# A change to a kernel

A Trainium2 kernel in Tile for eight cores. Each change is traced through the code before it is run; then its result is given, and at the end why.

## The inputs

From the reference program:

~~~python
kernel_name = 'mk_sandwich_d1_jaxref_r8_4f4f7a'
_drawn_inputs = setup_float32
def setup_float32(seed: int=0):
    np.random.seed(seed)
    _w = jnp.asarray
    def _L0_attn_setup():
        import jax, jax.numpy as jnp
        import numpy as np
        B, S, D = (4, 128, 128)
        H, M = (16, 64)
        HD = D // H
        key = jax.random.key(0)
        ks = jax.random.split(key, 8)
        return {'query': jax.random.normal(ks[0], (B, S, D), dtype=jnp.float32), 'w_qkv': jax.random.normal(ks[1], (3 * D, D), dtype=jnp.float32) * D ** (-0.5), 'b_qkv': jax.random.normal(ks[2], (3 * D,), dtype=jnp.float32) * 0.02, 'w_out': jax.random.normal(ks[3], (D, D), dtype=jnp.float32) * D ** (-0.5), 'b_out': jax.random.normal(ks[4], (D,), dtype=jnp.float32) * 0.02, 'freq_q': jax.random.normal(ks[5], (H, M, HD), dtype=jnp.float32), 'freq_k': jax.random.normal(ks[6], (H, M, HD), dtype=jnp.float32), 'freq_v': jax.random.normal(ks[7], (H, M, HD), dtype=jnp.float32)}
    _L0_attn_in = _L0_attn_setup()
    def _L0_ffn_setup():
        import jax, jax.numpy as jnp
        import numpy as np
        B, S, H, F, E, K = (2, 128, 128, 256, 8, 2)
        key = jax.random.key(0)
        ks = jax.random.split(key, 5)
        scale_h = 1.0 / np.sqrt(H)
        scale_f = 1.0 / np.sqrt(F)
        return {'inputs': jax.random.normal(ks[0], (B, S, H), dtype=jnp.float32), 'router_w': jax.random.normal(ks[1], (H, E), dtype=jnp.float32) * scale_h, 'w1': jax.random.normal(ks[2], (E, H, F), dtype=jnp.float32) * scale_h, 'w3': jax.random.normal(ks[3], (E, H, F), dtype=jnp.float32) * scale_h, 'w2': jax.random.normal(ks[4], (E, F, H), dtype=jnp.float32) * scale_f}
    _L0_ffn_in = _L0_ffn_setup()
    _d = {'L0_attn_query': _L0_attn_in['query'], 'L0_attn_w_qkv': _L0_attn_in['w_qkv'], 'L0_attn_b_qkv': _L0_attn_in['b_qkv'], 'L0_attn_w_out': _L0_attn_in['w_out'], 'L0_attn_b_out': _L0_attn_in['b_out'], 'L0_attn_freq_q': _L0_attn_in['freq_q'], 'L0_attn_freq_k': _L0_attn_in['freq_k'], 'L0_attn_freq_v': _L0_attn_in['freq_v'], 'L0_ffn_router_w': _L0_ffn_in['router_w'], 'L0_ffn_w1': _L0_ffn_in['w1'], 'L0_ffn_w3': _L0_ffn_in['w3'], 'L0_ffn_w2': _L0_ffn_in['w2']}
    _x0 = _d['L0_attn_query']
    _d['L0_attn_query'] = jax.random.normal(jax.random.fold_in(jax.random.key(0), 1), (8, 512, 128), dtype=_x0.dtype)
    del _x0
    return _d
def setup_float32(seed=0):
    import zlib
    import numpy as np
    out = dict(_drawn_inputs(seed))
    spreads = {}
    factors = {'L0_attn_b_out': 3.857}
    for name, (base, spread) in spreads.items():
        noise = np.random.default_rng([zlib.crc32(name.encode()), seed]).standard_normal(out[name].shape)
        drawn = base * np.exp(spread * noise) if base else spread * noise
        out[name] = jnp.asarray(drawn.astype(out[name].dtype))
    for name, factor in factors.items():
        out[name] = (out[name] * factor).astype(out[name].dtype)
    return out
def setup_inputs():
    return {k: jnp.asarray(v).astype(jnp.bfloat16) for k, v in setup_float32(0).items()}
~~~

## The kernel

This version passes the check below.

~~~python
from contextlib import ExitStack
import numpy as np
import ml_dtypes
from concourse import mybir
from concourse.libnrt import (
    PhysicalAddress,
    get_dma_mask_from_physical,
    logical_to_physical_core_id,
)
F32 = mybir.dt.float32
BF16 = mybir.dt.bfloat16
ALU = mybir.AluOpType
ACTF = mybir.ActivationFunctionType
AX = mybir.AxisListType
POOL = mybir.EngineType.Pool
SP = mybir.EngineType.SP
S, D, H, M, HD, E, FF = 512, 128, 16, 64, 8, 8, 256
EPS = 1e-5
def input_shard_spec():
    return {"L0_attn_query": (("core_a", "core_b", "hbm"), None, None)}
def _constants():
    t = np.arange(S)
    f = np.arange(M)
    ang = 2.0 * np.pi * ((t[:, None] * f[None, :]) % S) / S
    dft = np.concatenate([np.cos(ang), np.sin(ang)], axis=1)
    dft_p = dft.reshape(128, 4, 128)
    inv = np.ascontiguousarray(dft_p.transpose(2, 1, 0)).reshape(128, 512)
    blk = (np.arange(128)[:, None] // HD == np.arange(128)[None, :] // HD).astype(np.float32)
    c16 = np.concatenate([np.eye(128), np.eye(128) - 1.0 / 128], axis=1).astype(ml_dtypes.bfloat16)
    return (dft_p.reshape(128, 512).astype(np.float32), blk, inv.astype(np.float32),
            inv.astype(ml_dtypes.bfloat16), c16)
def kernel(tc, ins, outs):
    nc = tc.nc
    V, A, P, PE, SY = nc.vector, nc.scalar, nc.gpsimd, nc.tensor, nc.sync
    x_d = ins["L0_attn_query"]
    out_d = outs[0]
    np_dft, np_blk, np_d32, np_d16, np_c16 = _constants()
    dft_d = nc.inline_tensor(np_dft, name="k_dft")
    blk_d = nc.inline_tensor(np_blk, name="k_blk")
    d32_d = nc.inline_tensor(np_d32, name="k_d32")
    d16_d = nc.inline_tensor(np_d16, name="k_d16")
    c16_d = nc.inline_tensor(np_c16, name="k_c16")
    with (
        tc.sbuf_pool(name="sb", bufs=1) as sb,
        tc.sbuf_pool(name="work", bufs=4) as wk,
        tc.psum_pool(name="ps", bufs=1) as ps,
    ):
        _n = [0]
        def T(shape, dt=F32, name=None):
            _n[0] += 1
            return sb.tile(list(shape), dt, name=name or f"t{_n[0]}")
        def PS(tag):
            _n[0] += 1
            return ps.tile([128, 512], F32, name=f"p{_n[0]}", tag=tag, bufs=2)
        recv = T([128, 8, 4, 128], BF16, "recv")
        with tc.manual_schedule(), ExitStack() as stack:
            _body(tc, nc, ins, x_d, out_d, dft_d, blk_d, d32_d, d16_d, c16_d, T, PS, wk, recv, stack)
def _body(tc, nc, ins, x_d, out_d, dft_d, blk_d, d32_d, d16_d, c16_d, T, PS, wk, recv, stack):
    V, A, P, PE, SY = nc.vector, nc.scalar, nc.gpsimd, nc.tensor, nc.sync
    x = T([128, 4, 128], BF16, "x")
    SY.dma_start(out=x[:], in_=x_d[0].rearrange("(p c) d -> p c d", c=4))
    dft = T([128, 4, 128], F32, "dft")
    SY.dma_start(out=dft[:], in_=dft_d[:, :].rearrange("p (c f) -> p c f", c=4))
    c16 = T([128, 256], BF16, "c16")
    SY.dma_start(out=c16[:], in_=c16_d[:, :])
    wq = T([128, 3, 128], BF16, "wq")
    SY.dma_start(out=wq[:], in_=ins["L0_attn_w_qkv"][:, :].rearrange("(j o) d -> o j d", j=3))
    frv = T([128, 128], BF16, "frv")
    P.memset(frv[64:128], 0.0)
    combs = [T([128, 144], BF16, f"comb{h}") for h in range(2)]
    for h in range(2):
        P.memset(combs[h][:], 0.0)
    bq = T([128, 384], BF16, "bq")
    P.memset(bq[:], 0.0)
    fr = T([128, 128], BF16, "fr")
    P.dma_start(out=fr[0:64].rearrange("m (h d) -> m h d", h=H), in_=ins["L0_attn_freq_q"][:, :, :].rearrange("h m d -> m h d"))
    P.dma_start(out=fr[64:128].rearrange("m (h d) -> m h d", h=H), in_=ins["L0_attn_freq_k"][:, :, :].rearrange("h m d -> m h d"))
    P.dma_start(out=frv[0:64].rearrange("m (h d) -> m h d", h=H), in_=ins["L0_attn_freq_v"][:, :, :].rearrange("h m d -> m h d"))
    SY.dma_start(out=bq[0:1, :], in_=ins["L0_attn_b_qkv"][:].rearrange("(a p) -> a p", a=1))
    blk = T([128, 128], F32, "blk")
    SY.dma_start(out=blk[:], in_=blk_d[:, :])
    w1 = T([128, E, FF], BF16, "w1")
    w3 = T([128, E, FF], BF16, "w3")
    w2 = T([128, E, 2, 128], BF16, "w2")
    def load_w2(h):
        SY.dma_start(out=w2[:, 4 * h:4 * h + 4], in_=ins["L0_ffn_w2"][4 * h:4 * h + 4, :, :].rearrange("e (p g) h -> p e g h", g=2))
    load_w2(0)
    wo = T([128, 128], BF16, "wo")
    SY.dma_start(out=wo[:], in_=ins["L0_attn_w_out"][:, :])
    rw = T([128, 8], BF16, "rw")
    SY.dma_start(out=rw[:], in_=ins["L0_ffn_router_w"][:, :])
    bo = T([128, 128], BF16, "bo")
    V.memset(bo[:], 0.0)
    SY.dma_start(out=bo[:, 0:1], in_=ins["L0_attn_b_out"][:].rearrange("(p a) -> p a", a=1))
    load_w2(1)
    d16 = T([128, 4, 128], BF16, "d16")
    SY.dma_start(out=d16[:], in_=d16_d[:, :].rearrange("p (c f) -> p c f", c=4))
    d32 = T([128, 4, 128], F32, "d32")
    SY.dma_start(out=d32[:], in_=d32_d[:, :].rearrange("p (c f) -> p c f", c=4))
    SY.dma_start(out=w1[:], in_=ins["L0_ffn_w1"][:, :, :].rearrange("e h f -> h e f"))
    SY.dma_start(out=w3[:], in_=ins["L0_ffn_w3"][:, :, :].rearrange("e h f -> h e f"))
    ident, center = c16[:, 0:128], c16[:, 128:256]
    A.preload_act_table(ACTF.Abs_reciprocal_sqrt)
    wz = T([128, 512], BF16, "wz")
    V.memset(wz[:], 0.0)
    epst = T([128, 1], F32, "epst")
    V.memset(epst[:], EPS)
    mhalf = T([128, 4], F32, "mhalf")
    V.memset(mhalf[:], -0.5)
    prod = T([128, 2, 66], F32, "prod")
    V.memset(prod[:], 0.0)
    V.memset(prod[:, 0, 65:66], float(np.log(S - M)) / HD)
    e512 = T([128, 128], BF16, "e512")
    V.memset(e512[:], 0.0)
    V.memset(e512[0:1, 0:1], 512.0)
    def warm(n, cols=512, tag="c"):
        t = PS(tag)
        for _ in range(n):
            PE.matmul(t[:, 0:cols], wz[:, 0:128], wz[:, 0:cols], start=True, stop=True)
    warm(7)
    junk = T([128, 4, 128], BF16, "junk")
    stat = T([128, 4, 2], F32, "stat")
    stat3 = T([128, 4], F32, "stat3")
    mean, var1 = stat[:, :, 0], stat[:, :, 1]
    bst = T([128, 3, 6], F32, "bst")
    q3 = T([128, 1], F32, "q3")
    nm3 = T([128, 1], F32, "nm3")
    A.activation(junk[:, 3], x[:, 3], ACTF.Identity, scale=1.0 / 128, accum_out=stat3[:, 0:1])
    A.activation(junk[:, 3], x[:, 3], ACTF.Square, scale=128.0 ** -0.5, accum_out=q3[:])
    V.bn_stats(bst[:, 0], x[:, 0])
    V.bn_stats(bst[:, 1], x[:, 1])
    V.bn_aggr(stat[:, 0], bst[:, 0])
    V.bn_aggr(stat[:, 1], bst[:, 1])
    V.bn_stats(bst[:, 2], x[:, 2])
    V.scalar_tensor_tensor(nm3[:], stat3[:, 0:1], -1.0, stat3[:, 0:1], ALU.mult, ALU.mult)
    V.bn_aggr(stat3[:, 2:4], bst[:, 2])
    V.tensor_tensor(stat3[:, 1:2], q3[:], nm3[:], ALU.add)
    r1 = T([128, 2], F32, "r1")
    r1b = T([128, 2], F32, "r1b")
    A.activation(r1[:], stat[:, 0:2, 1], ACTF.Abs_reciprocal_sqrt, bias=epst[:])
    A.activation(r1b[:], stat3[:].rearrange("p (c k) -> p c k", k=2)[:, :, 1], ACTF.Abs_reciprocal_sqrt, bias=epst[:])
    A.preload_act_table(ACTF.Exp)
    xh = T([128, 4, 128], F32, "xh")
    V.tensor_scalar(xh[:, 0], x[:, 0], mean[:, 0:1], r1[:, 0:1], ALU.subtract, ALU.mult)
    V.tensor_scalar(xh[:, 1], x[:, 1], mean[:, 1:2], r1[:, 1:2], ALU.subtract, ALU.mult)
    P.tensor_scalar(xh[:, 3], x[:, 3], stat3[:, 0:1], r1b[:, 0:1], ALU.subtract, ALU.mult)
    V.tensor_scalar(xh[:, 2], x[:, 2], stat3[:, 2:3], r1b[:, 1:2], ALU.subtract, ALU.mult)
    V.tensor_copy(stat[:, 2], stat3[:, 2:4])
    V.tensor_copy(stat[:, 3], stat3[:, 0:2])
    xc = T([128, 4, 128], F32, "xc")
    P.tensor_tensor(xc[:], x[:], mean.unsqueeze(2).to_broadcast([128, 4, 128]), ALU.subtract)
    hident = T([128, 128], BF16, "hident")
    P.tensor_scalar(hident[:], ident, 0.5, None, ALU.mult)
    wt_ps, wt2_ps = PS("g"), PS("c")
    xf_ps = PS("u")
    for c in range(3):
        PE.matmul(xf_ps[:, 0:128], xh[:, c], dft[:, c], start=(c == 0), stop=False)
    PE.matmul(wt_ps[:, 128:256], wq[:, 1], ident, start=True, stop=True)
    PE.matmul(xf_ps[:, 0:128], xh[:, 3], dft[:, 3], start=False, stop=True)
    for j in (0, 2):
        PE.matmul(wt2_ps[:, j * 128:(j + 1) * 128], wq[:, j], ident, start=True, stop=True)
    f_ps = PS("g")
    PE.matmul(f_ps[:, 0:128], fr[:], ident, start=True, stop=True)
    wt = T([128, 384], F32, "wt")
    for j in (1, 0, 2):
        A.copy(wt[:, j * 128:(j + 1) * 128], (wt_ps if j == 1 else wt2_ps)[:, j * 128:(j + 1) * 128])
    xf = T([128, 128], F32, "xf")
    V.tensor_copy(xf[:], xf_ps[:, 0:128])
    def a_c(c):
        return a_ps[min(c, 2)][:, 128 if c == 3 else 0:][:, 0:128]
    w2s = T([128, 16], F32, "w2s")
    w2mf = T([128, 16], F32, "w2mf")
    w2c = T([128, E, 2, 128], BF16, "w2c")
    w2f = w2[:].rearrange("p e g h -> p (e g) h")
    w2cf = w2c[:].rearrange("p e g h -> p (e g) h")
    w2h = T([128, 8, 64], F32, "w2h")
    w2q = T([128, 8, 32], F32, "w2q")
    w2o = T([128, 16, 16], F32, "w2o")
    def w2fold(a):
        P.tensor_tensor(w2h[:], w2f[:, a:a + 8, 0:64], w2f[:, a:a + 8, 64:128], ALU.add)
        P.tensor_tensor(w2q[:], w2h[:, :, 0:32], w2h[:, :, 32:64], ALU.add)
        P.tensor_tensor(w2o[:, a:a + 8], w2q[:, :, 0:16], w2q[:, :, 16:32], ALU.add)
    def w2sum(a):
        V.reduce_sum(w2s[:, a:a + 8], w2o[:, a:a + 8], axis=AX.X)
    def w2mean(a):
        V.tensor_scalar(w2mf[:, a:a + 8], w2s[:, a:a + 8], -1.0 / 128, None, ALU.mult)
    def w2sub(a, b, engine=None):
        (engine or P).tensor_tensor(w2cf[:, a:b], w2f[:, a:b], w2mf[:, a:b].unsqueeze(2).to_broadcast([128, b - a, 128]), ALU.add)
    def bias(j, tag):
        t = PS(tag)
        PE.matmul(t[:, 0:128], bq[:, j * 128:(j + 1) * 128], e512[:], start=True, stop=False)
        return t
    def project(j, t):
        PE.matmul(t[:, 0:128], wt[:, j * 128:(j + 1) * 128], xf[:], start=False, stop=True)
        return t[:, 0:128].rearrange("p (r f) -> p r f", r=2)
    w2fold(0)
    w2fold(8)
    xt_ps = PS("y")
    for c in range(4):
        PE.matmul(xt_ps[:, c * 128:(c + 1) * 128], x[:, c], ident, start=True, stop=True)
    xt = T([128, 512], BF16, "xt")
    A.copy(xt[:], xt_ps[:])
    kb, qb, vb = bias(1, "u"), bias(0, "g"), bias(2, "c")
    ft = T([128, 192], F32, "ft")
    V.tensor_copy(ft[:, 0:128], f_ps[:, 0:128])
    gqk = T([128, 64], F32, "gqk")
    V.tensor_tensor(gqk[:], ft[:, 0:64], ft[:, 64:128], ALU.mult)
    k_ps = project(1, kb)
    q_ps = project(0, qb)
    v_ps = project(2, vb)
    kg = T([128, 2, 64], F32, "kg")
    V.tensor_tensor(kg[:], k_ps, gqk[:].unsqueeze(1).to_broadcast([128, 2, 64]), ALU.mult)
    rwc_ps = PS("y")
    PE.matmul(rwc_ps[:, 0:8], center, rw[:], start=True, stop=True)
    V.tensor_tensor(prod[:, :, 1:65], q_ps, kg[:], ALU.mult)
    rwc_hi = T([128, 8], BF16, "rwc_hi")
    V.tensor_copy(rwc_hi[:], rwc_ps[:, 0:8])
    rwc_lo = T([128, 8], BF16, "rwc_lo")
    V.tensor_tensor(rwc_lo[:], rwc_ps[:, 0:8], rwc_hi[:], ALU.subtract)
    wo_ps = PS("c")
    PE.matmul(wo_ps[:, 0:128], wo[:], center, start=True, stop=True)
    PE.matmul(wo_ps[:, 144:272], bo[:], center, start=True, stop=True)
    woc = T([128, 128], BF16, "woc")
    boc = T([128, 128], F32, "boc")
    A.copy(woc[:], wo_ps[:, 0:128])
    A.copy(boc[:], wo_ps[:, 144:272])
    PE.matmul(f_ps[:, 128:192], frv[:], ident[:, 0:64], start=True, stop=True)
    sc_ps = PS("u")
    PE.matmul(sc_ps[:, 0:66], blk[:], prod[:, 0], start=True, stop=False)
    PE.matmul(sc_ps[:, 0:66], blk[:], prod[:, 1], start=False, stop=True)
    PE.matmul(wo_ps[:, 128:136], wo[:], rwc_hi[:], start=True, stop=False)
    PE.matmul(wo_ps[:, 128:136], wo[:], rwc_lo[:], start=False, stop=True)
    PE.matmul(wo_ps[:, 272:280], bo[:], rwc_hi[:], start=True, stop=False)
    PE.matmul(wo_ps[:, 272:280], bo[:], rwc_lo[:], start=False, stop=True)
    V.tensor_copy(ft[:, 128:192], f_ps[:, 128:192])
    nmx = T([128, 1], F32, "nmx")
    V.reduce_max(nmx[:], sc_ps[:, 0:65], axis=AX.X, negate=True)
    ex = T([128, 65], F32, "ex")
    den = T([128, 1], F32, "den")
    A.activation(ex[:], sc_ps[:, 1:66], ACTF.Exp, bias=nmx[:], accum_out=den[:])
    xz_ps = PS("y")
    for c in range(4):
        PE.matmul(xz_ps[:, c * 8:c * 8 + 8], xt[:, c * 128:(c + 1) * 128], rwc_hi[:], start=True, stop=False)
        PE.matmul(xz_ps[:, c * 8:c * 8 + 8], xt[:, c * 128:(c + 1) * 128], rwc_lo[:], start=False, stop=True)
    warm(16, 128, "y")
    we = T([128, 8], F32, "we")
    V.tensor_copy(we[:], wo_ps[:, 128:136])
    bext = T([128, 8], F32, "bext")
    V.tensor_copy(bext[:], wo_ps[:, 272:280])
    vf = T([128, 2, 64], F32, "vf")
    V.tensor_tensor(vf[:], v_ps, ft[:, 128:192].unsqueeze(1).to_broadcast([128, 2, 64]), ALU.mult)
    xz = T([128, 4, 8], F32, "xz")
    V.tensor_copy(xz[:].rearrange("p c e -> p (c e)"), xz_ps[:, 0:32])
    rden = T([128, 1], F32, "rden")
    V.reciprocal(rden[:], den[:])
    o16 = T([128, 2, 64], BF16, "o16")
    o32 = T([128, 2, 64], F32, "o32")
    exb = ex[:, 0:64].unsqueeze(1).to_broadcast([128, 2, 64])
    V.scalar_tensor_tensor(o16[:], exb, rden[:], vf[:], ALU.mult, ALU.mult)
    V.scalar_tensor_tensor(o32[:], exb, rden[:], vf[:], ALU.mult, ALU.mult)
    A.preload_act_table(ACTF.Abs_reciprocal_sqrt)
    ow_ps = PS("u")
    PE.matmul(ow_ps[:, 0:128], o16[:].rearrange("p r f -> p (r f)"), woc[:], start=True, stop=True)
    warm(3, 128, "g")
    oe_ps = PS("u")
    PE.matmul(oe_ps[:, 0:8], o32[:].rearrange("p r f -> p (r f)"), we[:], start=True, stop=True)
    w2sum(0)
    ow = T([128, 128], BF16, "ow")
    V.tensor_tensor(ow[:], ow_ps[:, 0:128], boc[:], ALU.add)
    a_ps = [PS("y"), PS("y"), PS("c")]
    for c in range(4):
        PE.matmul(a_c(c), d16[:, c], ow[:], start=True, stop=True)
    w2mean(0)
    w2sub(0, 4)
    oe = T([128, 8], F32, "oe")
    V.tensor_tensor(oe[:], oe_ps[:, 0:8], bext[:], ALU.add)
    az_ps = [PS("u"), PS("u")]
    for c in range(4):
        PE.matmul(az_ps[c // 2][:, (c % 2) * 8:(c % 2) * 8 + 8], d32[:, c], oe[:], start=True, stop=True)
    cc = stack.enter_context(tc.collective(replica_groups=[list(range(8))], shared_outs=[recv[:]], sems=4))
    vp1 = T([128, 4], F32, "vp1")
    V.tensor_scalar(vp1[:], var1, 1.0 + EPS, None, ALU.add)
    qa = T([128, 4], F32, "qa")
    sxa = T([128, 4], F32, "sxa")
    ra = T([128, 4], F32, "ra")
    r2 = T([128, 4], F32, "r2")
    junk2 = T([128, 4, 128], BF16, "junk2")
    hA, hB = slice(0, 2), slice(2, 4)
    t1, t2, v2 = T([128, 4]), T([128, 4]), T([128, 4])
    z, z2, mx, dd, dr, sel, th = (T([128, 4, 8]) for _ in range(7))
    sm = T([128, 4])
    x1c = T([128, 4, 128], BF16, "x1c")
    x1 = T([128, 4, 128], F32, "x1")
    dg = T([128, 4, 128], BF16, "dg")
    xT = T([128, 512], BF16, "xT")
    def sq(c):
        A.activation(junk[:, c], a_c(c), ACTF.Square, accum_out=qa[:, c:c + 1])
    def sx(c):
        V.scalar_tensor_tensor(junk2[:, c], a_c(c), 1.0 / 64, x[:, c], ALU.mult, ALU.mult, accum_out=sxa[:, c:c + 1])
    def var2(h, k):
        if k == 0:
            V.scalar_tensor_tensor(t1[:, h], ra[:, h], -EPS, sxa[:, h], ALU.mult, ALU.add)
        elif k == 1:
            V.tensor_tensor(t2[:, h], t1[:, h], ra[:, h], ALU.mult)
        else:
            V.tensor_tensor(v2[:, h], t2[:, h], vp1[:, h], ALU.add)
    def residual(c):
        V.scalar_tensor_tensor(x1c[:, c], a_c(c), ra[:, c:c + 1], xc[:, c], ALU.mult, ALU.add)
    def diag(c):
        V.tensor_scalar(dg[:, c], ident, r2[:, c:c + 1], None, ALU.mult)
    def transpose(cs, tag):
        t = PS(tag)
        for i, c in enumerate(cs):
            PE.matmul(t[:, i * 128:(i + 1) * 128], x1c[:, c], dg[:, c], start=True, stop=True)
        return t
    def zed(h, k):
        if k == 0:
            V.tensor_tensor(z[:, h], az_ps[h.start // 2][:, 0:16].rearrange("p (c e) -> p c e", c=2),
                            ra[:, h].unsqueeze(2).to_broadcast([128, 2, 8]), ALU.mult)
        else:
            V.tensor_tensor(z2[:, h], z[:, h], xz[:, h], ALU.add)
    def top2(h):
        for c in range(h.start, h.stop):
            V.max(mx[:, c], z2[:, c])
    def spans(h, k=None):
        if k in (None, 0):
            V.tensor_tensor(sm[:, h], mx[:, h, 0], mx[:, h, 1], ALU.add)
            V.tensor_tensor(sel[:, h], z2[:, h], mx[:, h, 1:2].to_broadcast([128, 2, 8]), ALU.is_ge)
        if k in (None, 1):
            V.scalar_tensor_tensor(dd[:, h], z2[:, h], 2.0, sm[:, h].unsqueeze(2).to_broadcast([128, 2, 8]), ALU.mult, ALU.subtract)
    def scaled(h):
        V.tensor_tensor(dr[:, h], dd[:, h], r2[:, h].unsqueeze(2).to_broadcast([128, 2, 8]), ALU.mult)
    def tanh(h):
        A.activation(th[:, h], dr[:, h], ACTF.Tanh, scale=0.5)
    def combine(h):
        V.scalar_tensor_tensor(combs[h.start // 2][:, 0:16].rearrange("p (c e) -> p c e", c=2), th[:, h], 1.0, sel[:, h], ALU.add, ALU.mult)
    qe = T([128, 2], F32, "qe")
    sq(0)
    sq(1)
    sx(0)
    sx(1)
    A.activation(ra[:, hA], qa[:, hA], ACTF.Abs_reciprocal_sqrt, bias=epst[:], scale=1.0 / 128)
    sq(2)
    sq(3)
    P.tensor_scalar(qe[:], qa[:, hB], 1.0 / 128, EPS, ALU.mult, ALU.add)
    P.tensor_tensor(ra[:, hB], qe[:], mhalf[:, 0:2], ALU.pow)
    w2sub(4, 8)
    var2(hA, 0)
    zed(hA, 0)
    for c in range(2):
        A.activation(r2[:, c:c + 1], ra[:, c:c + 1], ACTF.Abs_reciprocal_sqrt, bias=vp1[:, c:c + 1], scale=t1[:, c:c + 1])
    A.preload_act_table(ACTF.Silu)
    residual(0)
    zed(hA, 1)
    residual(1)
    top2(hA)
    diag(0)
    diag(1)
    warm(9, 256, "g")
    xtA = transpose((0, 1), "g")
    spans(hA)
    scaled(hA)
    tanh(hA)
    V.tensor_copy(xT[:, 0:256], xtA[:, 0:256])
    w2sum(8)
    sx(2)
    combine(hA)
    w2mean(8)
    w2sub(8, 10)
    sx(3)
    ar = T([128, 2, 128], F32, "ar")
    zed(hB, 0)
    var2(hB, 0)
    xs = T([128, E, 512], BF16, "xs")
    sgs, hhs, cbps = {}, {}, {}
    y_ps = {}
    gps = {}
    def silu(i):
        sgs[i] = wk.tile([128, 512], BF16, name=f"sg{i}", tag="sg", bufs=12)
        A.activation(sgs[i][:], gps.pop(i)[:], ACTF.Silu)
    def G(i, silu_now=True, tag="g"):
        hf, e = divmod(i, E)
        g_ps = PS(tag)
        for f2 in range(2):
            PE.matmul(g_ps[:, f2 * 256:f2 * 256 + 256], w1[:, e, f2::2], xT[:, hf * 256:hf * 256 + 256], start=True, stop=True)
        gps[i] = g_ps
        if silu_now:
            silu(i)
    def CB(e, t, k=0):
        for c in range(2):
            PE.matmul(t[:, k * 256 + c * 128:k * 256 + c * 128 + 128],
                      combs[0][:, c * 8 + e:c * 8 + e + 1].to_broadcast([128, 128]), hident[:], start=True, stop=True)
    cbd = T([128, E, 512], BF16, "cbd")
    def spread(hf, e0):
        cols = slice(hf * 256, hf * 256 + 256)
        t = PS("c")
        for c in range(2):
            PE.matmul(t[:, c * 128:c * 128 + 128],
                      combs[hf][:, c * 8:c * 8 + 128], hident[:], start=True, stop=True)
        ct = T([128, 256], BF16, f"combT{hf}")
        A.copy(ct[:], t[:, 0:256])
        for e in range(e0, 8):
            SY.dma_start(out=cbd[:, e, cols], in_=ct[e:e + 1, :].unsqueeze(1).to_broadcast([1, 128, 256]))
    def xs_direct(e, t):
        V.tensor_tensor(xs[:, e, 0:256], t[:, 0:256], xT[:, 0:256], ALU.mult)
    def XS1(e, engine):
        engine.tensor_tensor(xs[:, e, 256:512], cbd[:, e, 256:512], xT[:, 256:512], ALU.mult)
    def XS(p):
        hf, q = divmod(p, 4)
        cols = slice(hf * 256, hf * 256 + 256)
        if p in cbps:
            cbs = wk.tile([128, 512], BF16, name=f"cbs{p}", tag="cbs", bufs=3)
            A.copy(cbs[:], cbps[p][:])
            src = cbs[:].rearrange("p (e t) -> p e t", e=2)
        else:
            src = cbd[:, 2 * q:2 * q + 2, cols]
        P.tensor_tensor(xs[:, 2 * q:2 * q + 2, cols], src,
                        xT[:, cols].unsqueeze(1).to_broadcast([128, 2, 256]), ALU.mult)
    third = []
    def U(i):
        hf, e = divmod(i, E)
        if i == 6:
            third.append(PS("c"))
        u_ps = third[0] if i >= 6 and i % 3 == 0 else PS("u")
        for f2 in range(2):
            PE.matmul(u_ps[:, f2 * 256:f2 * 256 + 256], w3[:, e, f2::2], xs[:, e, hf * 256:hf * 256 + 256], start=True, stop=True)
        hhs[i] = wk.tile([128, 512], BF16, name=f"hh{i}", tag="hh", bufs=6)
        sg, hh = sgs.pop(i), hhs[i]
        if i == 15:
            for c in range(2):
                h3, u3, g3 = (t[:].rearrange("p (f t) -> p f t", f=2)[:, :, c * 128:c * 128 + 128] for t in (hh, u_ps, sg))
                V.tensor_tensor(h3, u3, g3, ALU.mult)
        else:
            V.tensor_tensor(hh[:], u_ps[:], sg[:], ALU.mult)
    def W(i, cs=(0, 1)):
        hf, e = divmod(i, E)
        if e == 0:
            y = PS("y")
            if hf == 0:
                PE.matmul(y[:, 0:256], wz[:, 0:128], wz[:, 0:256], start=True, stop=False)
                y_ps[hf] = [y[:, 0:128], y[:, 128:256]]
            else:
                y_ps[hf] = [y[:, 0:128], PS("c")[:, 0:128]]
        hh = hhs[i]
        for c in cs:
            for f2 in range(2):
                PE.matmul(y_ps[hf][c], hh[:, f2 * 256 + c * 128:f2 * 256 + c * 128 + 128],
                          w2c[:, e, f2], start=(hf == 1 and e == 0 and f2 == 0),
                          stop=(e == E - 1 and f2 == 1 and (hf == 1 or c == 1)))
    yscs = []
    qy = [T([128, 2], F32, f"qy{h}") for h in range(2)]
    ry = [T([128, 2], F32, f"ry{h}") for h in range(2)]
    def squares(hf):
        for c in range(2):
            A.activation(junk[:, c], y_ps[hf][c], ACTF.Square, accum_out=qy[hf][:, c:c + 1])
    def rstd_pow(hf):
        vy = T([128, 2], F32, f"vy{hf}")
        P.tensor_scalar(vy[:], qy[hf][:], 1.0 / 128, EPS, ALU.mult, ALU.add)
        P.tensor_tensor(ry[hf][:], vy[:], mhalf[:, 0:2], ALU.pow)
    def output(hf, c):
        V.scalar_tensor_tensor(recv[:, 0, 2 * hf + c], y_ps[hf][c], ry[hf][:, c:c + 1],
                               x1[:, 2 * hf + c], ALU.mult, ALU.add)
    late = {1: (1, 6), 2: (6, 8)}
    def gather(hf):
        half = slice(2 * hf, 2 * hf + 2)
        pieces = [half] if hf == 0 else [slice(2, 3), slice(3, 4)]
        for arm in tc.SwitchCoreId([POOL, SP]):
            r = arm.logical % 8
            base = arm.logical - r
            phys = lambda lg: logical_to_physical_core_id(lg, arm.node_id_4, trn_type="TRN2")
            engines = lambda k: bin(get_dma_mask_from_physical(phys(base + k), phys(base))).count("1")
            if r:
                dst = PhysicalAddress.from_phys(phys(base))
                sem = 0 if hf == 0 else next(g for g in late if late[g][0] <= r < late[g][1])
                for piece in pieces:
                    cc.remote_dma(recv[:, r, piece], recv[:, 0, piece], remote_sem=cc.sems[sem],
                                  pid=dst.pnc, routing_id=dst.rid, local_sem=cc.sems[3],
                                  dma_engine_mask=get_dma_mask_from_physical(phys(arm.logical), phys(base)))
                if hf == 1:
                    cc.wait_inc(cc.sems[3], 3 * engines(r), acquire_for_writing=[recv[:, 0]], block_collective=True)
            else:
                out_v = out_d[:, :, :].rearrange("b (p c) d -> p b c d", c=4)
                SY.dma_start(out=out_v[:, 0:1, half], in_=recv[:, 0:1, half])
                cc.wait_entry_barrier(synchronizes=[recv[:, 1:8, half]])
                for sem, (lo, hi) in ({0: (1, 8)} if hf == 0 else late).items():
                    cc.wait_inc(cc.sems[sem], len(pieces) * sum(engines(k) for k in range(lo, hi)),
                                acquire=[recv[:, lo:hi, half]])
                    SY.dma_start(out=out_v[:, lo:hi, half], in_=recv[:, lo:hi, half])
    G(0, silu_now=False)
    silu(0)
    G(1, silu_now=False)
    cb0 = [PS("u"), PS("u")]
    CB(0, cb0[0])
    spread(0, 4)
    xs_direct(0, cb0[0])
    var2(hB, 1)
    zed(hB, 1)
    var2(hB, 2)
    P.tensor_tensor(r2[:, hB], v2[:, hB], mhalf[:, 0:2], ALU.pow)
    CB(1, cb0[1])
    xs_direct(1, cb0[1])
    top2(hB)
    cbps[1] = PS("y")
    CB(2, cbps[1], 0)
    CB(3, cbps[1], 1)
    XS(1)
    for c in (2, 3):
        A.activation(ar[:, c - 2], a_c(c), ACTF.Identity, scale=ra[:, c:c + 1])
    P.tensor_tensor(x1c[:, hB], ar[:], xc[:, hB], ALU.add)
    silu(1)
    G(2, silu_now=False, tag="y")
    U(0)
    spans(hB)
    scaled(hB)
    tanh(hB)
    silu(2)
    G(3)
    combine(hB)
    U(1)
    G(4, silu_now=False, tag="c")
    W(0)
    spread(1, 0)
    silu(4)
    XS(2)
    XS(3)
    w2sub(10, 12)
    diag(2)
    diag(3)
    w2sub(12, 14, V)
    G(5, silu_now=False)
    U(2)
    W(1)
    U(3)
    w2sub(14, 16, V)
    G(6, silu_now=False)
    xtB = transpose((2, 3), "c")
    silu(5)
    A.copy(xT[:, 256:512], xtB[:, 0:256])
    silu(6)
    W(2)
    XS(4)
    XS(5)
    XS(6)
    XS1(6, P)
    done = 3
    for i in range(4, 10):
        U(i)
        if i == 4:
            G(7)
        lag = 1 if i < 5 else 2
        if i > 7:
            G(i + 3)
        while done <= i - lag:
            W(done)
            done += 1
        if i == 9:
            squares(0)
        if i < 7:
            G(i + 4)
    rstd_pow(0)
    U(10)
    G(13)
    U(11)
    XS1(7, V)
    G(14)
    U(12)
    G(15)
    for c in range(2):
        ysc = wk.tile([128, 128], F32, name=f"ysc{c}", tag="ysc", bufs=2)
        A.activation(ysc[:], y_ps[0][c], ACTF.Identity, bias=mean[:, c:c + 1], scale=ry[0][:, c:c + 1])
        yscs.append(ysc)
    A.preload_act_table(ACTF.Abs_reciprocal_sqrt)
    U(13)
    for c in range(2):
        P.tensor_tensor(recv[:, 0, c], yscs[c][:], x1c[:, c], ALU.add)
    gather(0)
    P.tensor_tensor(x1[:, hB], x1c[:, hB], mean[:, hB].unsqueeze(2).to_broadcast([128, 2, 128]), ALU.add)
    W(8)
    U(14)
    W(9)
    U(15)
    W(10)
    W(11)
    W(12, (0,))
    W(13, (0,))
    W(12, (1,))
    W(13, (1,))
    W(14, (0,))
    W(15, (0,))
    W(14, (1,))
    W(15, (1,))
    y0, y1 = y_ps[1]
    yb = T([128, 8], F32, "yb")
    A.activation(junk[:, 0], y0, ACTF.Square, accum_out=qy[1][:, 0:1])
    A.activation(ry[1][:, 0:1], qy[1][:, 0:1], ACTF.Abs_reciprocal_sqrt, bias=epst[:], scale=1.0 / 128)
    V.bn_stats(yb[:, 0:6], y1)
    V.bn_aggr(yb[:, 6:8], yb[:, 0:6])
    A.activation(ry[1][:, 1:2], yb[:, 7:8], ACTF.Abs_reciprocal_sqrt, bias=epst[:])
    output(1, 0)
    output(1, 1)
    gather(1)
~~~

## The check

Each version is built for the chip and then run in the instruction-level simulator with its race detector on. The run must end, and the outputs must be finite and agree with the reference within bounds. A version can fail by a data race, a semaphore race, a deadlock, NaN or inf, wrong values, a read of memory that it has not written, or a refusal by the build. The simulator fills memory that was never written with NaN and refuses most reads of bytes that still belong to an earlier tile. Tile gives a tile its slot at its first write; tiles of one tag take their slots in the order in which the code first writes them, while other ready work may be reordered; a deadlock over slots is found when the kernel is built.

## Change 1, to the kernel above

~~~diff
--- before.py
+++ after.py
@@ -371,6 +371,10 @@
     ar = T([128, 2, 128], F32, "ar")
     zed(hB, 0)
     var2(hB, 0)
+    var2(hB, 1)
+    zed(hB, 1)
+    var2(hB, 2)
+    P.tensor_tensor(r2[:, hB], v2[:, hB], mhalf[:, 0:2], ALU.pow)
     xs = T([128, E, 512], BF16, "xs")
     sgs, hhs, cbps = {}, {}, {}
     y_ps = {}
@@ -452,11 +456,9 @@
     ry = [T([128, 2], F32, f"ry{h}") for h in range(2)]
     def squares(hf):
         for c in range(2):
-            A.activation(junk[:, c], y_ps[hf][c], ACTF.Square, accum_out=qy[hf][:, c:c + 1])
+            A.activation(junk[:, c], y_ps[hf][c], ACTF.Square, scale=128 ** -0.5, accum_out=qy[hf][:, c:c + 1])
     def rstd_pow(hf):
-        vy = T([128, 2], F32, f"vy{hf}")
-        P.tensor_scalar(vy[:], qy[hf][:], 1.0 / 128, EPS, ALU.mult, ALU.add)
-        P.tensor_tensor(ry[hf][:], vy[:], mhalf[:, 0:2], ALU.pow)
+        P.tensor_scalar(ry[hf][:], qy[hf][:], EPS, -0.5, ALU.add, ALU.pow)
     def output(hf, c):
         V.scalar_tensor_tensor(recv[:, 0, 2 * hf + c], y_ps[hf][c], ry[hf][:, c:c + 1],
                                x1[:, 2 * hf + c], ALU.mult, ALU.add)
@@ -488,30 +490,26 @@
                     SY.dma_start(out=out_v[:, lo:hi, half], in_=recv[:, lo:hi, half])
     G(0, silu_now=False)
     silu(0)
-    G(1, silu_now=False)
     cb0 = [PS("u"), PS("u")]
     CB(0, cb0[0])
     spread(0, 4)
     xs_direct(0, cb0[0])
-    var2(hB, 1)
-    zed(hB, 1)
-    var2(hB, 2)
-    P.tensor_tensor(r2[:, hB], v2[:, hB], mhalf[:, 0:2], ALU.pow)
+    top2(hB)
     CB(1, cb0[1])
-    xs_direct(1, cb0[1])
-    top2(hB)
     cbps[1] = PS("y")
     CB(2, cbps[1], 0)
     CB(3, cbps[1], 1)
+    spans(hB)
+    xs_direct(1, cb0[1])
+    G(1, silu_now=False)
     XS(1)
     for c in (2, 3):
         A.activation(ar[:, c - 2], a_c(c), ACTF.Identity, scale=ra[:, c:c + 1])
     P.tensor_tensor(x1c[:, hB], ar[:], xc[:, hB], ALU.add)
     silu(1)
+    scaled(hB)
+    U(0)
     G(2, silu_now=False, tag="y")
-    U(0)
-    spans(hB)
-    scaled(hB)
     tanh(hB)
     silu(2)
     G(3)
@@ -557,25 +555,25 @@
             squares(0)
         if i < 7:
             G(i + 4)
+    U(10)
     rstd_pow(0)
-    U(10)
     G(13)
     U(11)
     XS1(7, V)
     G(14)
-    U(12)
-    G(15)
     for c in range(2):
         ysc = wk.tile([128, 128], F32, name=f"ysc{c}", tag="ysc", bufs=2)
         A.activation(ysc[:], y_ps[0][c], ACTF.Identity, bias=mean[:, c:c + 1], scale=ry[0][:, c:c + 1])
         yscs.append(ysc)
-    A.preload_act_table(ACTF.Abs_reciprocal_sqrt)
-    U(13)
     for c in range(2):
         P.tensor_tensor(recv[:, 0, c], yscs[c][:], x1c[:, c], ALU.add)
+    U(12)
+    W(8)
+    G(15)
+    A.preload_act_table(ACTF.Abs_reciprocal_sqrt)
     gather(0)
+    U(13)
     P.tensor_tensor(x1[:, hB], x1c[:, hB], mean[:, hB].unsqueeze(2).to_broadcast([128, 2, 128]), ALU.add)
-    W(8)
     U(14)
     W(9)
     U(15)
~~~

### Trace

1. Hunks in order.
 - (a) `var2(hB, 1)`, `zed(hB, 1)`, `var2(hB, 2)` and the Pool `r2[:, hB]` pow move up to just after `var2(hB, 0)`; buffers t2, z2, v2, r2.
 - (b) `squares` gains `scale=128 ** -0.5`; `rstd_pow` becomes one Pool `tensor_scalar` with add then pow; tile vy goes.
 - (c) `G(1)` (tag g) moves behind CB(3); `top2`, `spans`, `scaled` for hB move up; `U(0)` (tag u) goes ahead of `G(2)` (tag y).
 - (d) In the tail, `rstd_pow(0)` follows U(10); the ysc and recv writes go before U(12); `W(8)` (tags y and c) goes before `G(15)`; the table preload follows G(15); `gather(0)` precedes U(13).

2. Hunk (a), producers. t2 = t1·ra needs t1[hB] from `var2(hB, 0)` on the line above and ra[hB] from the Pool pow placed before `w2sub(4, 8)`. `zed(hB, 1)` reads z[hB], written by `zed(hB, 0)` two lines up, and xz, copied long before. v2 reads t2 and vp1. Every name is defined above the new place: `var2` and `zed` before `sq(0)`, mhalf at the start. No read precedes its writer.

3. Does the early pow block Pool in a cycle? Pool order is qe, ra pow, w2sub(4,8), w2sub(8,10), r2 pow, XS(1). The r2 pow waits for Vector's v2. Vector before that waits for ra[hB] (earlier on Pool) and for a_ps and az_ps matmuls issued before any G. Nothing Vector needs there sits behind the pow on Pool, so the queues drain.

4. Hunk (b), values. Square of (y·128^-0.5) summed over 128 columns is sum(y²)/128. Then (q + EPS)^-0.5 equals the old two-op result. `squares` is called only with hf=0, and `rstd_pow` likewise; half 1 keeps its own `scale=1.0 / 128` on an unscaled sum, so no factor is applied twice. Legality: qy and ry are fp32 SBUF tiles [128,2], so Pool touches no PSUM, which the Trainium skill's PSUM page forbids it. Whether pow may be the second op of a Pool tensor_scalar the skill does not say; the kernel uses Pool tensor_scalar with two ops and Pool pow separately. A small risk remains.

5. Hunk (c), slots. Tag u: az_ps[0], az_ps[1], cb0[0], cb0[1], then U(0), U(1). cb0[0] and cb0[1] need `zed(hA, 0)` and `zed(hB, 0)`, both earlier. U(0) needs cb0[0] freed by `xs_direct(0)`; U(1) needs cb0[1] freed by `xs_direct(1)`, before U(0)'s multiply on Vector. Tag y: a_ps[0], a_ps[1], cbps[1], G(2), y of W(0), y of W(8). cbps[1] and G(2) need residual(0) and residual(1), done earlier. Moving U(0) past G(2) leaves the order inside each tag alone. Tag g: warm(9), xtA, G(0), G(1), G(3): G(1) needs the xT copy, already issued; G(3) needs silu(0).

6. Could the engines wait on each other here? TensorE: G(0), CB(0), spread(0), CB(1), CB(2), CB(3), G(1), U(0), G(2), G(3). ScalarE: silu(0), ct copy, cbs copy, two ar, silu(1), tanh, silu(2). Vector: xs_direct(0), top2, spans, xs_direct(1), scaled, U(0) multiply, combine. scaled needs r2, whose pow precedes XS(1) on Pool. U(0)'s multiply needs sg0 and U(0)'s matmuls, which need only xs[0]. silu(1) still follows G(1)'s write. tanh needs scaled, ahead of U(0)'s multiply. Each wait points backward.

7. Data of hB: top2 writes mx before `spans(hB)` reads it; dd precedes scaled; sel precedes combine. `diag(2)` reads r2 later. These orders hold.

8. Hunk (d), hh and sg. At i=9 the inner loop runs W up to 7, so y_ps[0] is complete when `squares(0)` is called. hh has 6 slots: U(12) needs hh6 freed by W(6), U(13) needs W(7), U(14) needs W(8), U(15) needs W(9); all are earlier. sg15 in 12 slots needs sg3, read by U(3).

9. Does the earlier W(8) overwrite a bank that ysc reads? Tag y: W(0)'s bank succeeds cbps[1]; W(8) succeeds G(2), freed by silu(2), so y_ps[0] may still be live. Tag c: a_ps[2], spread0, G(4), spread1, xtB, third, W(8): the last follows xtB, freed by its copy into xT. third stays live until U(15), in the other slot. Separate banks.

10. ScalarE tail: silu(13), silu(14), two ysc, silu(15), then the preload. ysc waits for Pool's pow, which waits for squares, earlier on ScalarE. G(15)'s g slot needs silu(13), ahead of ysc. Silu's last use now precedes the preload; Identity sits in every set by the ScalarE page.

11. gather(0) sends recv[:,0,0:2], written by Pool just before; U(13) uses neither Pool nor SP. Semaphore counts are untouched: 1+2 pieces still meet `3 * engines(r)`. `output` writes recv[:,0,2:4], disjoint.

12. Weighing: no fault was found. The riskiest new access is W(8)'s earlier PSUM write, closed by `silu(2)` and the xtB copy having freed its slots; the fused add/pow is the residual build risk. The forecast is a pass.

Verdict before the run: it passes the check (chance of passing: 92 in 100).

### Result

The version was refused by the build.

~~~text
AssertionError: tensor_scalar on nc.gpsimd: op0=add and op1=pow must each be one of bypass, add, subtract, mult, max, min, is_equal, is_gt, is_ge, is_le, is_lt, the Pool engine's TENSOR_SCALAR op set (neuron-cc: NCC_IXCG966 "Instruction engine check failed (Pool)"; a bit-vector op pair is a Vector-engine-only form there, NCC_IBIR766). not_equal and the bit-vector ops run on nc.vector.tensor_scalar; divide, pow, mod and abs_max on neither engine's tensor_scalar
~~~

## Trying a fix

The message refuses a `tensor_scalar` on `nc.gpsimd` with op0=add and op1=pow. The only call with that pair is the changed line of `rstd_pow`, `P.tensor_scalar(ry[hf][:], qy[hf][:], EPS, -0.5, ALU.add, ALU.pow)`. The list admits add but not pow, and says that pow runs on neither engine's `tensor_scalar`, so moving the call to Vector cures nothing. Step 4 left this open as a risk. A repair must raise `qy + EPS` to -0.5 by another form. The `r2[:, hB]` and `ra[:, hB]` lines already take Pool's `tensor_tensor` with pow and `mhalf`; that keeps the folded `scale=128 ** -0.5` and needs `vy` back for the sum. The kernel's other Pool `tensor_scalar` calls use only mult, add and subtract, so no other place needs mending.

~~~diff
--- before.py
+++ after.py
@@ -459,5 +459,7 @@
             A.activation(junk[:, c], y_ps[hf][c], ACTF.Square, scale=128 ** -0.5, accum_out=qy[hf][:, c:c + 1])
     def rstd_pow(hf):
-        P.tensor_scalar(ry[hf][:], qy[hf][:], EPS, -0.5, ALU.add, ALU.pow)
+        vy = T([128, 2], F32, f"vy{hf}")
+        P.tensor_scalar(vy[:], qy[hf][:], EPS, None, ALU.add)
+        P.tensor_tensor(ry[hf][:], vy[:], mhalf[:, 0:2], ALU.pow)
     def output(hf, c):
         V.scalar_tensor_tensor(recv[:, 0, 2 * hf + c], y_ps[hf][c], ry[hf][:, c:c + 1],
~~~

Both Pool forms already stand in the accepted kernel, and the 1/128 is applied once, in `squares`. `vy0` returns with the 8 bytes per partition it had before. A second fault could hide in the moved lines: in tag y `W(8)` follows `G(2)`, freed by `silu(2)`; in tag c it follows `xtB`, freed by its copy; `U(0)` and `U(1)` follow the two `xs_direct` reads. None of these waits points forward, so a pass is likely. Chance of passing: 92 in 100.

The patched version passed the check.

The run confirms the cause: with the pow on a Pool `tensor_tensor`, the build, the race detector and the values all pass, and the moved lines hide no second fault that the check finds. The patch cures the fault for the check; the patched version was not run on a chip. It gives up only the joining of the add and the power in one instruction. The code shows no other place to mend.

## Why change 1 failed

The deciding rule is the op set that the build's message states for a Pool `tensor_scalar`: it binds each op of the instruction on its own. Before the change, `rstd_pow` kept to it, with `ALU.mult, ALU.add` in the `tensor_scalar` and the power in a `tensor_tensor` against `mhalf`. The folded 1/128 was never at fault and stays.

On a chip. The build refuses this version, so no program exists and nothing reaches a chip.

The trace in hindsight. Step 4 stood on the deciding line and did not settle it. It noted that the kernel "uses Pool tensor_scalar with two ops and Pool pow separately", then left "A small risk remains". Step 12 carried that as "residual build risk" and still forecast a pass. What was assumed is that ops allowed in two different Pool instructions may be joined in one.

Listing the ops by instruction would have shown the gap. On Pool, the earlier kernel writes `ALU.pow` only as `P.tensor_tensor(..., mhalf[...], ALU.pow)`, fed by a tile memset to -0.5. A whole exponent tile in place of an immediate is a hint that the immediate form may be refused; the message states the rule.

Step 2 miscounts one distance: `zed(hB, 0)` stands three lines above `zed(hB, 1)`, not two, though the order it claims holds. Step 3's Pool list begins at the qe line, with `w2sub(0, 4)` and other Pool work ahead of it. Its list of what Vector waits for is incomplete: among others it lacks the `xtA` matmuls, ScalarE's `ra[:, hA]`, `r2[:, hA]` and `tanh(hA)`, and Pool's `xc` and `w2fold(8)`. All of these are issued before the moved pow, so its conclusion is unaffected. Step 6 says that `U(0)`'s matmuls need only xs[0]; they also read `w3`, loaded by a DMA issued near the start, which adds no wait that points forward. The slot and wait orders of steps 5 to 11 are not contradicted by the patched version, which keeps those lines and passed.

To carry over. When a change fuses two instructions into one, check each op against what that instruction accepts on that engine; `pow` in a Pool `tensor_tensor` does not make it legal in a Pool `tensor_scalar`.
